# SBUF layout of the on-chip transposed weights (w1T, w2T, a2T, b1T), the jobs that fill them and the matmuls that read them

A Trainium2 kernel in raw Bass, reviewed for correctness before it was run.

## The reference

~~~python
import numpy as np
import jax
import jax.numpy as jnp
def _softmax(x, axis=-1):
    return jax.nn.softmax(x, axis=axis)
def _gelu(x):
    return jax.nn.gelu(x, approximate=True)
def _silu(x):
    return jax.nn.silu(x)
def _sigmoid(x):
    return jax.nn.sigmoid(x)
def _layernorm(x, axis=-1, eps=1e-05):
    m = jnp.mean(x, axis=axis, keepdims=True)
    v = jnp.var(x, axis=axis, keepdims=True)
    return (x - m) / jnp.sqrt(v + eps)
def _scatter_add(tgt, idx, src, axis=0):
    return tgt.at[idx].add(src)
def _segment_sum(src, seg, n):
    return jax.ops.segment_sum(src, seg, n)
kernel_name = 'mk_adaln_ffn_d1_seqx_r4_7a4c13'
def setup_inputs(seed: int=0):
    np.random.seed(seed)
    _w = jnp.asarray
    def _rec_inputs():
        import jax
        import jax.numpy as jnp
        _rk = jax.random.key(seed)
        x = 7.22e-05 + 1 * jax.random.normal(jax.random.fold_in(_rk, 1), (32, 256, 256), jnp.float32)
        _lenS = 256 - jax.random.randint(jax.random.fold_in(_rk, 7), (32,), 0, max(1, 256 // 4) + 1, jnp.int32)
        _lenS2 = 256 - jax.random.randint(jax.random.fold_in(_rk, 8), (32,), 0, max(1, 256 // 4) + 1, jnp.int32)
        fside_BxSxS_0 = 4.13588e-05 + 0.999923 * jax.random.normal(jax.random.fold_in(_rk, 11), (32, 256, 256), jnp.float32)
        itok_B_0_5 = jax.random.randint(jax.random.fold_in(_rk, 12), (32,), 0, 6, jnp.int32)
        return (x, fside_BxSxS_0, itok_B_0_5)
    x, fside_BxSxS_0, itok_B_0_5 = _rec_inputs()
    def _L0_cond_setup():
        import jax, jax.numpy as jnp
        import numpy as np
        B, S, D = (8, 256, 256)
        NUM_STAGES = 6
        key = jax.random.key(seed)
        k1, k2, k3, k4, k5 = jax.random.split(key, 5)
        return {'query': jax.random.normal(k1, (B, S, D), dtype=jnp.float32), 'key': jax.random.normal(k2, (B, S, D), dtype=jnp.float32), 'value': jax.random.normal(k3, (B, S, D), dtype=jnp.float32), 'braak_embed': jax.random.normal(k4, (NUM_STAGES, D), dtype=jnp.float32), 'braak_stages': jax.random.randint(k5, (B,), 0, NUM_STAGES, dtype=jnp.int64)}
    _L0_cond_all = _L0_cond_setup()
    _L0_cond_in = {k: v for k, v in _L0_cond_all.items() if k in ('braak_embed',)}
    del _L0_cond_all
    def _L0_ffn_setup():
        import jax, jax.numpy as jnp
        import numpy as np
        B, S, D, F, E, R, K = (1, 128, 256, 1024, 8, 16, 2)
        SCALING = 32.0 / 16.0
        EPS = 1e-06
        def _forward(x, norm_w, w1, w3, w2, gate_w, a1, b1, a3, b3, a2, b2):
            Bq, Sq, Dq = x.shape
            nx = x * jax.lax.rsqrt(jnp.mean(x * x, axis=-1, keepdims=True) + EPS) * norm_w
            t = nx.reshape(-1, Dq)
            probs = jax.nn.softmax(t @ gate_w.T, axis=-1)
            topw, topi = jax.lax.top_k(probs, K)
            topw = topw / jnp.sum(topw, axis=-1, keepdims=True)
            weights = jnp.sum(jax.nn.one_hot(topi, E, dtype=t.dtype) * topw[..., None], axis=1)
            base1 = t @ w1.T
            base3 = t @ w3.T
            h1 = base1[None] + SCALING * jnp.einsum('etr,efr->etf', jnp.einsum('td,erd->etr', t, a1), b1)
            h3 = base3[None] + SCALING * jnp.einsum('etr,efr->etf', jnp.einsum('td,erd->etr', t, a3), b3)
            act = jax.nn.silu(h1) * h3
            out_e = jnp.einsum('etf,df->etd', act, w2) + SCALING * jnp.einsum('etr,edr->etd', jnp.einsum('etf,erf->etr', act, a2), b2)
            out = jnp.einsum('te,etd->td', weights, out_e)
            return out.reshape(Bq, Sq, Dq)
        key = jax.random.key(seed)
        ks = jax.random.split(key, 12)
        w = lambda k, shape: jax.random.normal(k, shape, dtype=jnp.float32) * 0.02
        return {'x': jax.random.normal(ks[0], (B, S, D), dtype=jnp.float32), 'norm_w': jnp.ones((D,), jnp.float32), 'w1': w(ks[1], (F, D)), 'w3': w(ks[2], (F, D)), 'w2': w(ks[3], (D, F)), 'gate_w': w(ks[4], (E, D)), 'a1': w(ks[5], (E, R, D)), 'b1': w(ks[6], (E, F, R)), 'a3': w(ks[7], (E, R, D)), 'b3': w(ks[8], (E, F, R)), 'a2': w(ks[9], (E, R, F)), 'b2': w(ks[10], (E, D, R))}
    _L0_ffn_all = _L0_ffn_setup()
    _L0_ffn_in = {k: v for k, v in _L0_ffn_all.items() if k in ('norm_w', 'w1', 'w3', 'w2', 'gate_w', 'a1', 'b1', 'a3', 'b3', 'a2', 'b2')}
    del _L0_ffn_all
    return {'x': x, 'fside_BxSxS_0': fside_BxSxS_0, 'itok_B_0_5': itok_B_0_5, 'L0_cond_braak_embed': _L0_cond_in['braak_embed'], 'L0_ffn_norm_w': _L0_ffn_in['norm_w'], 'L0_ffn_w1': _L0_ffn_in['w1'], 'L0_ffn_w3': _L0_ffn_in['w3'], 'L0_ffn_w2': _L0_ffn_in['w2'], 'L0_ffn_gate_w': _L0_ffn_in['gate_w'], 'L0_ffn_a1': _L0_ffn_in['a1'], 'L0_ffn_b1': _L0_ffn_in['b1'], 'L0_ffn_a3': _L0_ffn_in['a3'], 'L0_ffn_b3': _L0_ffn_in['b3'], 'L0_ffn_a2': _L0_ffn_in['a2'], 'L0_ffn_b2': _L0_ffn_in['b2']}
def reference(x, fside_BxSxS_0, itok_B_0_5, L0_cond_braak_embed, L0_ffn_norm_w, L0_ffn_w1, L0_ffn_w3, L0_ffn_w2, L0_ffn_gate_w, L0_ffn_a1, L0_ffn_b1, L0_ffn_a3, L0_ffn_b3, L0_ffn_a2, L0_ffn_b2):
    import jax
    import jax.numpy as jnp
    def _L0_cond_ref(query, key, value, braak_embed, braak_stages):
        import jax, jax.numpy as jnp
        import numpy as np
        B, S, D = (8, 256, 256)
        NUM_STAGES = 6
        bias = braak_embed[braak_stages][..., None]
        q = query + bias
        attn = jnp.einsum('bsd,btd->bst', q, key)
        attn = jax.nn.softmax(attn, axis=-1)
        return jnp.einsum('bst,btd->bsd', attn, value)
    def _L0_ffn_ref(x, norm_w, w1, w3, w2, gate_w, a1, b1, a3, b3, a2, b2):
        import jax, jax.numpy as jnp
        import numpy as np
        B, S, D, F, E, R, K = (1, 128, 256, 1024, 8, 16, 2)
        SCALING = 32.0 / 16.0
        EPS = 1e-06
        def _forward(x, norm_w, w1, w3, w2, gate_w, a1, b1, a3, b3, a2, b2):
            Bq, Sq, Dq = x.shape
            nx = x * jax.lax.rsqrt(jnp.mean(x * x, axis=-1, keepdims=True) + EPS) * norm_w
            t = nx.reshape(-1, Dq)
            probs = jax.nn.softmax(t @ gate_w.T, axis=-1)
            topw, topi = jax.lax.top_k(probs, K)
            topw = topw / jnp.sum(topw, axis=-1, keepdims=True)
            weights = jnp.sum(jax.nn.one_hot(topi, E, dtype=t.dtype) * topw[..., None], axis=1)
            base1 = t @ w1.T
            base3 = t @ w3.T
            h1 = base1[None] + SCALING * jnp.einsum('etr,efr->etf', jnp.einsum('td,erd->etr', t, a1), b1)
            h3 = base3[None] + SCALING * jnp.einsum('etr,efr->etf', jnp.einsum('td,erd->etr', t, a3), b3)
            act = jax.nn.silu(h1) * h3
            out_e = jnp.einsum('etf,df->etd', act, w2) + SCALING * jnp.einsum('etr,edr->etd', jnp.einsum('etf,erf->etr', act, a2), b2)
            out = jnp.einsum('te,etd->td', weights, out_e)
            return out.reshape(Bq, Sq, Dq)
        return _forward(x, norm_w, w1, w3, w2, gate_w, a1, b1, a3, b3, a2, b2)
    x = x + _L0_ffn_ref(_L0_cond_ref(x, fside_BxSxS_0, fside_BxSxS_0, L0_cond_braak_embed, itok_B_0_5), L0_ffn_norm_w, L0_ffn_w1, L0_ffn_w3, L0_ffn_w2, L0_ffn_gate_w, L0_ffn_a1, L0_ffn_b1, L0_ffn_a3, L0_ffn_b3, L0_ffn_a2, L0_ffn_b2)
    return x
_drawn_inputs = setup_inputs
def setup_inputs(seed=0):
    import zlib
    import numpy as np
    out = dict(_drawn_inputs(seed))
    spreads = {'L0_ffn_norm_w': (1.0, 0.6)}
    factors = {'L0_ffn_gate_w': 8.0,
     'L0_ffn_a1': 8.0,
     'L0_ffn_b1': 8.0,
     'L0_ffn_a3': 8.0,
     'L0_ffn_b3': 8.0,
     'L0_ffn_a2': 8.0,
     'L0_ffn_b2': 8.0}
    for name, (base, spread) in spreads.items():
        noise = np.random.default_rng([zlib.crc32(name.encode()), seed]).standard_normal(out[name].shape)
        drawn = base * np.exp(spread * noise) if base else spread * noise
        out[name] = jnp.asarray(drawn.astype(out[name].dtype))
    for name, factor in factors.items():
        out[name] = (out[name] * factor).astype(out[name].dtype)
    return out
~~~

## The kernel before

This version passed the check below.

Parts that the change does not touch are left out, as marked.

~~~python
from contextlib import ExitStack
import concourse.bass as bass
from concourse import mybir
from concourse.alu_op_type import AluOpType as ALU
F32 = mybir.dt.float32
F32R = mybir.dt.float32r
BF16 = mybir.dt.bfloat16
I32 = mybir.dt.int32
ACT = mybir.ActivationFunctionType
AXIS = mybir.AxisListType
P = 128
BATCH, S, D = 32, 256, 256
F, E, R = 1024, 8, 16
STAGES = 6
ER = E * R
SC = S // P
DC = D // P
FC = F // P
TILE = 512
KT = TILE // P
TILES = BATCH * S // TILE
COLS = BATCH * SC
SCALING = 32.0 / 16.0
EPS = 1e-06
RING = 4
S_RING = 3
GROUP = 4
GCOLS = GROUP * SC
RSQRT_SEED = float(0x5F3759DF)
def adaln_moe_ffn(nc, x, side, itok, embed, norm_w, w1, w3, w2, gate_w, a1, b1, a3, b3, a2, b2, out):
    ctx = ExitStack()
    with ctx:
        def sem(name):
            return ctx.enter_context(nc.semaphore(name))
        def sems(name, n):
            return [sem(f"{name}{k}") for k in range(n)]
        def sb(stack, name, shape, dt=F32):
            return stack.enter_context(nc.sbuf_tensor(name, shape, dt))
        bank = [ctx.enter_context(nc.psum_tensor(f"bank{k}", [P, 512], F32)) for k in range(8)]
        t_scratch = nc.dram_tensor("t_scratch", [BATCH * P, DC * S], F32, kind="Internal").ap()
        hot_scratch = nc.dram_tensor("hot_scratch", [2, E, COLS, P], BF16, kind="Internal").ap()
        scale_scratch = nc.dram_tensor("scale_scratch", [2, COLS, P], F32, kind="Internal").ap()
        sb(ctx, "pad_w", [P, 352])
        ident = sb(ctx, "ident", [P, P])
        def split(name, shape, stack=ctx, gaps=(0, 0)):
            parts = []
            for part, words in zip(("_hi", "_lo"), gaps):
                if words:
                    sb(stack, name + part + "_gap", [P, words])
                parts.append(sb(stack, name + part, shape, F32R))
            return tuple(parts)
        w1T = split("w1T", [P, DC, F])
        w3T = split("w3T", [P, DC, F])
        w2T = split("w2T", [P, FC, D], gaps=(16, 24))
        a2T = split("a2T", [P, FC, ER], gaps=(88, 0))
        a13T = split("a13T", [P, DC, 2, ER])
        b1T = split("b1T", [ER, F])
        b3T = split("b3T", [ER, F])
        b2T = split("b2T", [ER, D], gaps=(72, 32))
        sb(ctx, "pad_b2T", [P, 24])
        rank_key = sb(ctx, "rank_key", [P, E])
        stage_id = sb(ctx, "stage_id", [STAGES, 1])
        gateT = sb(ctx, "gateT", [P, DC, E])
        w_first = sb(ctx, "w_first", [P, COLS])
        logits = sb(ctx, "logits", [P, COLS, E])
        mean_sq = sb(ctx, "mean_sq", [P, COLS])
        row_sum = sb(ctx, "row_sum", [P, COLS])
        g_eps = sb(ctx, "g_eps", [P, GCOLS])
        g_logits = sb(ctx, "g_logits", [P, GCOLS, E])
        g_z = sb(ctx, "g_z", [P, GCOLS])
        g_top1 = sb(ctx, "g_top1", [P, GCOLS])
        g_top2 = sb(ctx, "g_top2", [P, GCOLS])
        g_best = sb(ctx, "g_best", [P, GCOLS])
        g_key = sb(ctx, "g_key", [P, GCOLS, E])
        g_hot1 = sb(ctx, "g_hot1", [P, GCOLS, E])
        g_hot2 = sb(ctx, "g_hot2", [P, GCOLS, E])
        g_y = sb(ctx, "g_y", [P, GCOLS])
        g_t = sb(ctx, "g_t", [P, GCOLS])
        hots = sb(ctx, "hots", [P, 2, E, GCOLS])
        scales = sb(ctx, "scales", [P, 2, GCOLS])
# ... lines 81 to 88 left out
        O_STRIDE = P + 32
        GATE = slice(P, P + E)
# ... lines 91 to 97 left out
        b3_by_j = sb(early, "b3_by_j", [P, FC, E, R])
        a1_in = sb(early, "a1_in", [ER, D])
        a3_in = sb(early, "a3_in", [ER, D])
        a2_in = sb(early, "a2_in", [ER, F])
        b2_in = sb(early, "b2_in", [P, DC, E, R])
        x_in = [sb(early, f"x_in{k}", [P, SC, D]) for k in range(RING)]
        kv = [sb(early, f"kv{k}", [P, SC, D]) for k in range(RING)]
        q = [sb(early, f"q{k}", [P, SC, D]) for k in range(2)]
        qT = [split(f"qT{k}", [P, DC * S], early) for k in range(2)]
        kT = [split(f"kT{k}", [P, DC * S], early, ((8, 16), (24, 32))[k]) for k in range(2)]
        sb(early, "pad_kT", [P, 48])
        prob = [sb(early, f"prob{k}", [P, SC, S]) for k in range(2)]
        value = [split(f"value{k}", [P, SC, D], early) for k in range(2)]
        probT = [split(f"probT{k}", [P, SC * S], early, ((16, 16), (32, 48))[k]) for k in range(2)]
        sb(early, "pad_probT", [P, 16])
        oT = [sb(early, f"oT{k}", [P, DC, SC, O_STRIDE]) for k in range(2)]
# ... lines 114 to 221 left out
        br_hi_ready = sem("br_hi_ready")
        down_in_ready = sem("down_in_ready")
        z_done = sem("z_done")
        y_done = sem("y_done")
        z_in_ready = sem("z_in_ready")
        sa_ready = sem("sa_ready")
        last_br_ready = sem("last_br_ready")
        z_a_ready = sem("z_a_ready")
        z_b_ready = sem("z_b_ready")
        z_ready = sem("z_ready")
        z_hi_ready = sem("z_hi_ready")
        z_lo_ready = sem("z_lo_ready")
        y_ready = sem("y_ready")
        y_scaled_ready = sem("y_scaled_ready")
        out_a_ready = sem("out_a_ready")
        out_b_ready = sem("out_b_ready")
        out_block_ready = sem("out_block_ready")
        block = ctx.enter_context(nc.Block())
        def f32(ap):
            return ap.bitcast(F32)
        jobs = []
        def nw_at(c):
            return nw[:, c:c + 1]
        a13_in = (a1_in, a3_in)
        jobs.append(([(128 * (2 * c + w), 128, a13_in[w][:, c * P:(c + 1) * P], ER)
                      for c in range(DC) for w in range(2)],
                     [(256 * c, 256, a13T[0][:, c].rearrange("p w e -> p (w e)"),
                       a13T[1][:, c].rearrange("p w e -> p (w e)"), nw_at(c)) for c in range(DC)]))
        for src, dst in ((w1_in, w1T), (w3_in, w3T)):
            for c in range(DC):
                for j0 in range(0, FC, 4):
                    jobs.append(([(128 * k, 128, src[:, j0 + k, c * P:(c + 1) * P], P) for k in range(4)],
                                 [(0, 512, dst[0][:, c, j0 * P:(j0 + 4) * P],
                                   dst[1][:, c, j0 * P:(j0 + 4) * P], nw_at(c))]))
        W2_JOB = len(jobs)
        for j0 in range(0, FC, 2):
            jobs.append(([(128 * (2 * k + c), 128, w2_in[:, c, j0 + k:F:FC], P)
                          for k in range(2) for c in range(DC)],
                         [(0, 512, w2T[0][:, j0:j0 + 2].rearrange("p j d -> p (j d)"),
                           w2T[1][:, j0:j0 + 2].rearrange("p j d -> p (j d)"), 1.0)]))
        B_JOB = len(jobs)
        for src, dst in ((b1_by_j, b1T), (b3_by_j, b3T)):
            for j0 in range(0, FC, 4):
                jobs.append(([(128 * k, 128, src[:, j0 + k].rearrange("p e r -> p (e r)"), P) for k in range(4)],
                             [(0, 512, dst[0][:, j0 * P:(j0 + 4) * P],
                               dst[1][:, j0 * P:(j0 + 4) * P], SCALING)]))
        A2_JOB = len(jobs)
        for j0 in range(0, FC, 4):
            jobs.append(([(128 * k, 128, a2_in[:, j0 + k:F:FC], ER) for k in range(4)],
                         [(0, 512, a2T[0][:, j0:j0 + 4].rearrange("p j e -> p (j e)"),
                           a2T[1][:, j0:j0 + 4].rearrange("p j e -> p (j e)"), 1.0)]))
        B2_JOB = len(jobs)
        jobs.append(([(128 * c, 128, b2_in[:, c].rearrange("p e r -> p (e r)"), P) for c in range(DC)],
                     [(0, 256, b2T[0][:, :], b2T[1][:, :], SCALING)]))
        JOBS = len(jobs)
        JOBS_PER_STEP = 2
        HEAD_JOBS = 1
        JOB_STEPS = range((JOBS - HEAD_JOBS + JOBS_PER_STEP - 1) // JOBS_PER_STEP)
        B_STEPS = range(3, 5)
        A13_JOB, W1_JOB, W3_JOB = 0, 1, 5
        B_LOADS, GATE_LOADS, A13_LOADS, B2_LOADS = 2, 2, 2, 2
        ROUTE_STEP = JOB_STEPS[-1] + 1
        TILE_LOADS = 16 * 5
        def jobs_of(c):
            first = HEAD_JOBS + JOBS_PER_STEP * c
            return range(first, min(first + JOBS_PER_STEP, JOBS))
        qT_bank, kT_bank, score_bank, probT_bank, o_bank, gate_bank, row_bank, bias_bank = bank
        w_bank = bank[6:8]
        EXTRA_JOB = 3
        def job_bank(n):
            return gate_bank if n == EXTRA_JOB else w_bank[n % 2]
        GATE_STRIDE = P + E
        DVE_BIAS = 4
        ROWS_STEP = ROUTE_STEP + 10
        TILE_STEPS = range(ROWS_STEP + 1, ROWS_STEP + 7)
        T0_STEPS = range(27, 29)
        def group_in(c):
            return c // 2 + 1
        ROUTE_TILES = range(0, TILES - 2, 2)
        def v_order(c):
            return (0, 2, 1, 3) if c == 0 else (0, 1, 2, 3)
        def v_count(c, k):
            return 4 * c + v_order(c).index(k) + 1
        def chunk_no(c, j=0):
            return FC * c + j
        def s_at(c, j):
            k = chunk_no(c, j) % S_RING
            return s_hi[k], s_lo[k]
        def by_half(ap):
            return ap.rearrange("p b d s -> p d b s")
        def of_tile(ap):
            return ap.rearrange("p d (b s) -> p d b s", b=2)
        h1_bank, h3_bank = (bank[0], bank[2]), (bank[1], bank[3])
        y_bank, sa_bank, ba_bank = (bank[4], bank[5]), bank[6], bank[7]
        @block.sync
        def _(sp):
# ... lines 318 to 336 left out
            def store_rows(r):
                sp.wait_ge(rows_copied, r + 1)
                cols = bass.ds(GCOLS * r, GCOLS)
                sp.dma_start(hot_scratch[:, :, cols].rearrange("w e c n -> (w e) c n"), hot_rows[:, :]
                             ).then_inc(rows_stored, 16)
                sp.dma_start(scale_scratch[:, cols], scale_rows[:, :]).then_inc(rows_stored, 16)
            def step(c):
                if c + 3 < BATCH:
# ... lines 345 to 438 left out
            load_x(1)
            def tile(c, routes=False):
                load_tile(c + 1)
                store_out(c - 1)
# ... lines 443 to 454 left out
        def _(pool):
# ... lines 456 to 459 left out
            nc.gpsimd.iota(rank_key[:, :], pattern=[[-1, E]], base=E, channel_multiplier=0,
                           allow_small_or_imprecise_dtypes=True).then_inc(const_ready, 1)
            nc.gpsimd.iota(stage_id[:, :], pattern=[[0, 1]], base=0, channel_multiplier=1,
                           allow_small_or_imprecise_dtypes=True).then_inc(const_ready, 1)
            def value_low(c):
                pool.wait_ge(value_hi_ready, c + 1)
# ... lines 466 to 496 left out
            for c in range(BATCH):
# ... lines 498 to 500 left out
                if c in B_STEPS:
                    src, dst = ((b1_in, b1_by_j), (b3_in, b3_by_j))[c - B_STEPS[0]]
                    pool.wait_ge(b_loaded, 16 * B_LOADS)
                    nc.gpsimd.tensor_copy(dst[:, :, :, :].rearrange("p j e r -> p e j r"),
                                          src[:, :, :].rearrange("p e (j r) -> p e j r", j=FC)
                                          ).then_inc(b_ordered, 1)
            def v_low(c, k):
                pool.wait_ge(v_hi_ready, v_count(c, k))
                nc.gpsimd.tensor_tensor(v_lo[k][:, :], v_full[k][:, :], f32(v_hi[k][:, :]),
                                        ALU.subtract).then_inc(v_lo_ready, 1)
            def add_residual(c):
                half = x_out[c % 2][:, KT // 2:KT, :]
                pool.wait_ge(y_scaled_ready, c + 1)
                pool.wait_ge(x_loaded[c % 2], 16 * (c // 2 + 1))
                nc.gpsimd.tensor_tensor(half, y_scaled[:, :, :], half, ALU.add).then_inc(out_b_ready, 1)
            for k in v_order(0):
                v_low(0, k)
            t_low(1)
            def tile(c):
                for k in v_order(c):
                    v_low(c, k)
                add_residual(c - 1)
                t_low(c + 1)
            for c in range(1, TILES - 1):
                tile(c)
            for k in v_order(TILES - 1):
                v_low(TILES - 1, k)
            add_residual(TILES - 2)
        @block.scalar
        def _(act):
            def weight_high(n):
                act.wait_ge(wT_ready, n + 1)
                for col, cols, hi, lo, scale in jobs[n][1]:
                    last = nc.scalar.activation(hi, job_bank(n)[:, col:col + cols], ACT.Copy, scale=scale)
                last.then_inc(w_hi_ready, 1)
            def qk_high(c):
                act.wait_ge(qkT_ready, c + 1)
                nc.scalar.activation(qT[c % 2][0][:, :], qT_bank[:, :], ACT.Copy).then_inc(qT_hi_ready, 1)
                nc.scalar.activation(kT[c % 2][0][:, :], kT_bank[:, :], ACT.Copy).then_inc(kT_hi_ready, 1)
            def first_qk_high():
                act.wait_ge(kT_ready, 1)
                nc.scalar.activation(kT[0][0][:, :], kT_bank[:, :], ACT.Copy).then_inc(kT_hi_ready, 1)
                act.wait_ge(qkT_ready, 1)
                nc.scalar.activation(qT[0][0][:, :], qT_bank[:, :], ACT.Copy).then_inc(qT_hi_ready, 1)
            def value_high(c):
                act.wait_ge(kv_loaded[c % RING], 16 * (c // RING + 1))
                nc.scalar.activation(value[c % 2][0][:, :, :], kv[c % RING][:, :, :], ACT.Copy
                                     ).then_inc(value_hi_ready, 1)
            def exp(c):
                act.wait_ge(max_ready, c + 1)
                for h in range(SC):
                    last = nc.scalar.activation(prob[c % 2][:, h, :], score_bank[:, h * S:(h + 1) * S], ACT.Exp,
                                                bias=neg_max[c % 2][:, h:h + 1],
                                                accum_out=row_sum[:, SC * c + h:SC * c + h + 1])
                last.then_inc(prob_ready, 1)
            def probT_high(c):
                act.wait_ge(probT_ready, c + 1)
                nc.scalar.activation(probT[c % 2][0][:, :], probT_bank[:, :], ACT.Copy).then_inc(probT_hi_ready, 1)
            def copy_oT(c):
                act.wait_ge(o_ready, c + 1)
                if c >= 2:
                    act.wait_ge(t_stored[c % 2], 16 * (c // 2))
                nc.scalar.activation(oT[c % 2][:, :, :, 0:P].rearrange("p d h s -> p (d h) s"),
                                     o_bank[:, :].rearrange("p (n s) -> p n s", s=P), ACT.Copy).then_inc(oT_copied, 1)
            def exp_gap(r):
                act.wait_ge(gap_ready, r + 1)
                nc.scalar.activation(scales[:, 0, :], g_t[:, :], ACT.Exp).then_inc(rho_ready, 1)
            def copy_rows(r, src, first=False):
                act.wait_ge(rows_ready, r + 1)
                if not first:
                    act.wait_ge(rows_stored, 32 * r)
                nc.scalar.activation(hot_rows[:, :], src[:, 0:P], ACT.Copy)
                nc.scalar.activation(scale_rows[:, :], src[0:2 * GCOLS, P:2 * P], ACT.Copy).then_inc(rows_copied, 1)
            def copy_gate():
                act.wait_ge(gate_wT_ready, 1)
                for c in range(DC):
                    last = nc.scalar.activation(gateT[:, c, :], o_bank[:, c * E:(c + 1) * E], ACT.Copy,
                                                scale=nw_at(c))
                last.then_inc(gate_w_copied, 1)
            def step(c, jobs_here=False):
                if c == 1:
                    exp(c)
# ... lines 583 to 600 left out
            act.dma_start(nw[:, :], norm_w.rearrange("(c p) -> p c", p=P),
                          allow_slow_non_contiguous=True).then_inc(gate_loaded, 16)
            act.dma_start(gate_in[:, :], gate_w).then_inc(gate_loaded, 16)
            first_qk_high()
# ... lines 605 to 615 left out
            def v_high(c, k):
                act.wait_ge(v_ready, v_count(c, k))
                nc.scalar.activation(v_hi[k][:, :], v_full[k][:, :], ACT.Copy).then_inc(v_hi_ready, 1)
            def first_silu(c, j):
                act.wait_ge(h1_first, chunk_no(c, j) + 1)
# ... lines 621 to 624 left out
            def down_high(c, j):
# ... lines 626 to 628 left out
                act.wait_ge(act_br_ready, n + 1)
                nc.scalar.activation(br_hi[j % 2][:, :], act_br[j % 2][:, :], ACT.Copy).then_inc(br_hi_ready, 1)
                act.wait_ge(act_s_ready, n + 1)
                if n >= S_RING:
                    act.wait_ge(y_done, n - S_RING + 1)
                nc.scalar.activation(s_at(c, j)[0][:, :], act_s[j % 2][:, :], ACT.Copy).then_inc(s_hi_ready, 1)
            def z_high(c):
                act.wait_ge(z_ready, c + 1)
                nc.scalar.activation(z_hi[:, :], z_a[:, :], ACT.Copy).then_inc(z_hi_ready, 1)
            def last_z_high(c):
                for h in range(2):
                    act.wait_ge(z_ready, c + h + 1)
                    cols = slice(h * TILE // 2, (h + 1) * TILE // 2)
                    nc.scalar.activation(z_hi[:, cols], z_a[:, cols], ACT.Copy).then_inc(z_hi_ready, 1)
            def scale_y(c):
                act.wait_ge(y_ready, 2 * c + 2)
# ... lines 645 to 648 left out
                last.then_inc(y_scaled_ready, 1)
            def act_tile(c, first=False, last=False, routes=False):
                v_high(c, v_order(c)[0])
                v_high(c, v_order(c)[1])
                if first:
                    copy_oT(BATCH - 1)
                else:
                    second_silu(c - 1, FC - 1)
                    act.wait_ge(h3_second, chunk_no(c))
# ... lines 658 to 679 left out
            def first_t_high(dc):
                act.wait_ge(t_scaled_ready, 1)
                last = nc.scalar.activation(t_hi[0][:, dc].rearrange("p (b s) -> p b s", b=2), t_in[0][:, :, dc],
                                            ACT.Copy)
                if dc == DC - 1:
                    last.then_inc(t_hi_ready, 1)
            copy_rows(0, row_bank, first=True)
            for c in range(ROWS_STEP, BATCH):
                step(c)
                if c - 1 in T0_STEPS:
                    first_t_high(c - 1 - T0_STEPS[0])
            end = TILES - 1
            for c in range(TILES):
                act_tile(c, first=c == 0, last=c == end, routes=c in ROUTE_TILES)
            down_high(end, FC - 1)
            last_z_high(end)
        @block.vector
        def _(dve):
            nc.vector.memset(gram_diag[:, 0, :], 0.0).then_inc(warm_ready, 1)
            dve.wait_ge(itok_loaded, 16)
            dve.wait_ge(const_ready, 4)
            nc.vector.tensor_copy(itok_f[:, :], itok_in[:, :]).then_inc(stage_ready, 1)
            dve.wait_ge(stage_ready, 1)
            nc.vector.tensor_scalar(stage_hot[:, :], itok_f[:, :], stage_id[:, 0:1], None, ALU.is_equal
                                    ).then_inc(stage_ready, 1)
            dve.wait_ge(bias_ready, 1)
            nc.vector.tensor_copy(bias[:, :, :].rearrange("p h b -> p (h b)"), bias_bank[:, 0:SC * BATCH]
                                  ).then_inc(bias_copied, 1)
            dve.wait_ge(bias_copied, 1)
            def weight_low(n):
                dve.wait_ge(w_hi_ready, n + 1)
                for col, cols, hi, lo, scale in jobs[n][1]:
                    last = nc.vector.scalar_tensor_tensor(lo, job_bank(n)[:, col:col + cols], scale, f32(hi),
                                                          ALU.mult, ALU.subtract)
                last.then_inc(w_lo_ready, 1)
            def add_first_bias(c):
                if c >= 2:
                    dve.wait_ge(qkT_ready, c - 1)
                dve.wait_ge(xs_loaded[c], 16)
                for h in range(SC):
                    last = nc.vector.tensor_scalar(q[c % 2][:, h, :], x_in[c][:, h, :], bias[:, h, c:c + 1], None, ALU.add)
                    if c == 0 and h == 0:
                        last.then_inc(q_half_ready, 1)
                last.then_inc(q_ready, 1)
            def qk_low(c):
                dve.wait_ge(qT_hi_ready, c + 1)
                nc.vector.tensor_tensor(qT[c % 2][1][:, :], qT_bank[:, :], f32(qT[c % 2][0][:, :]), ALU.subtract)
                dve.wait_ge(kT_hi_ready, c + 1)
                nc.vector.tensor_tensor(kT[c % 2][1][:, :], kT_bank[:, :], f32(kT[c % 2][0][:, :]), ALU.subtract
                                        ).then_inc(qkT_lo_ready, 1)
            def first_qk_low():
                dve.wait_ge(kT_hi_ready, 1)
                nc.vector.tensor_tensor(kT[0][1][:, :], kT_bank[:, :], f32(kT[0][0][:, :]), ALU.subtract
                                        ).then_inc(kT_lo_ready, 1)
# ... lines 734 to 736 left out
            def row_max(c):
                dve.wait_ge(scores_ready, c + 1)
                nc.vector.tensor_reduce(neg_max[c % 2][:, :], score_bank[:, :].rearrange("p (h t) -> p h t", h=SC),
                                        AXIS.X, ALU.max, negate=True).then_inc(max_ready, 1)
            def probT_low(c):
                dve.wait_ge(probT_hi_ready, c + 1)
                nc.vector.tensor_tensor(probT[c % 2][1][:, :], probT_bank[:, :], f32(probT[c % 2][0][:, :]),
                                        ALU.subtract).then_inc(probT_lo_ready, 1)
            def keep_gate(c):
                dve.wait_ge(gate_ready, c + 1)
                cols = bass.ds(SC * c, SC)
                halves = gate_bank[:, 0:SC * GATE_STRIDE].rearrange("p (h n) -> p h n", h=SC)
                for h in range(SC):
                    nc.vector.scalar_tensor_tensor(gram_diag[:, h, :], halves[:, h, 0:P], 1.0 / D, ident[:, :],
                                                   ALU.mult, ALU.mult, accum_out=mean_sq[:, SC * c + h:SC * c + h + 1])
                nc.vector.tensor_scalar(logits[:, cols, :], halves[:, :, GATE], 1.0, None, ALU.mult
                                        ).then_inc(gate_read, 1)
            ROUTE_OPS = 30
# ... lines 755 to 757 left out
            def bcast(ap):
                return ap.unsqueeze(2).to_broadcast([P, GCOLS, E])
            rank = rank_key[:, :].unsqueeze(1).to_broadcast([P, GCOLS, E])
            def pick_best(r, k, best):
# ... lines 762 to 782 left out
            def route_hot2(r):
                pick_hot(r, 11, g_hot2)
            def route_hots(r, first=False):
                if not first:
                    dve.wait_ge(rows_ready, r)
# ... lines 788 to 819 left out
            def scale_t(c, dc):
                ins = nc.vector.tensor_tensor(t_in[c % 2][:, :, dc, :], t_in[c % 2][:, :, dc, :],
                                              rstd[c % 2][:, :].rearrange("p (b s) -> p b s", b=2), ALU.mult)
                if dc == DC - 1:
                    ins.then_inc(t_scaled_ready, 1)
            def wait_tile(c, buffer_used=True):
                dve.wait_ge(tile_loaded[c % 2], TILE_LOADS * (c // 2 + 1))
                if buffer_used:
                    dve.wait_ge(t_lo_ready, c)
            def load_weight(c, buffer_used=True):
                if buffer_used:
                    dve.wait_ge(out_a_ready, c - 1)
# ... lines 832 to 834 left out
            def beside(c):
# ... lines 836 to 855 left out
                if c == T0_STEPS[0]:
                    wait_tile(0, buffer_used=False)
                    scale_t(0, 0)
                if c == T0_STEPS[1]:
                    scale_t(0, 1)
                    load_weight(0, buffer_used=False)
            def step(c, jobs_here=False):
                if c != 1:
                    row_max(c)
# ... lines 865 to 883 left out
            for n in range(HEAD_JOBS):
                weight_low(n)
            def mask_u(c, first=False):
                dve.wait_ge(u_ready, c + 1)
                if first:
# ... lines 889 to 900 left out
            def second_act(c, j):
# ... lines 902 to 911 left out
                nc.vector.tensor_tensor(act_s[j % 2][:, :], act_a[j % 2][:, :], act_br[j % 2][:, :], ALU.add
                                        ).then_inc(act_s_ready, 1)
            def down_low(c, j, last=False):
                n = chunk_no(c, j)
                dve.wait_ge(br_hi_ready, n + 1)
# ... lines 917 to 924 left out
            def last_mask_z(c):
                dve.wait_ge(z_in_ready, 1)
                nc.vector.tensor_tensor(z_b[:, :], ba_bank[:, :], mask_d[c % 2][:, :], ALU.mult).then_inc(z_b_ready, 1)
                dve.wait_ge(sa_ready, 1)
                halves = [slice(h * TILE // 2, (h + 1) * TILE // 2) for h in range(2)]
                for h, cols in enumerate(halves):
# ... lines 931 to 933 left out
                    dve.wait_ge(z_a_ready, c + h + 1)
                    nc.vector.tensor_tensor(z_a[:, cols], z_a[:, cols], z_b[:, cols], ALU.add).then_inc(z_ready, 1)
                for h, cols in enumerate(halves):
                    dve.wait_ge(z_hi_ready, c + h + 1)
                    nc.vector.tensor_tensor(z_lo[:, cols], z_a[:, cols], f32(z_hi[:, cols]), ALU.subtract
                                            ).then_inc(z_lo_ready, 1)
            def mask_z(c):
                n = c + 1
                dve.wait_ge(z_done, chunk_no(c, FC))
                nc.vector.tensor_tensor(z_b[:, :], ba_bank[:, :], mask_d[c % 2][:, :], ALU.mult).then_inc(z_b_ready, 1)
                nc.vector.tensor_tensor(z_a[:, :], sa_bank[:, :], mask1[c % 2][:, :], ALU.mult).then_inc(z_a_ready, 1)
                dve.wait_ge(z_b_ready, n)
                dve.wait_ge(z_a_ready, n)
# ... lines 947 to 958 left out
            def last_add_residual(c):
                dve.wait_ge(x_loaded[c % 2], 16 * (c // 2 + 1))
                for k in range(KT):
                    dve.wait_ge(y_ready, 2 * c + k // 2 + 1)
                    nc.vector.scalar_tensor_tensor(x_out[c % 2][:, k, :], y_bank[k // 2][:, k % 2 * D:(k % 2 + 1) * D],
                                                   rt[c % 2][:, k:k + 1], x_out[c % 2][:, k, :],
                                                   ALU.mult, ALU.add).then_inc(out_block_ready, 1)
            def dve_tile(c, first=False, last=False, routes=False):
                mask_u(c, first)
                if first:
# ... lines 969 to 1010 left out
        def _(pe):
            def product(dst, w, x_parts, start, stop, grouped=True):
                (w_hi, w_lo), (x_hi, x_lo) = w, x_parts
                nc.tensor.matmul(dst, w_hi, x_hi, start=start, stop=False, skip_group_check=not grouped)
                nc.tensor.matmul(dst, w_hi, x_lo, start=False, stop=False, skip_group_check=not grouped)
                return nc.tensor.matmul(dst, w_lo, x_hi, start=False, stop=stop, skip_group_check=not grouped)
            def at(parts, *index):
                return parts[0][index], parts[1][index]
            ALL = slice(None)
# ... lines 1020 to 1031 left out
            def weight_job(n):
# ... lines 1033 to 1053 left out
                last.then_inc(wT_ready, 1)
            def transpose_seq(src, dst):
                for dc in range(DC):
                    for h in range(SC):
# ... lines 1058 to 1106 left out
            def attend(c):
# ... lines 1108 to 1114 left out
                last.then_inc(o_ready, 1)
            def gate(c, first=False):
                if first:
                    pe.wait_ge(gate_placed, 2)
# ... lines 1119 to 1132 left out
            def transpose_gate():
# ... lines 1134 to 1137 left out
                last.then_inc(gate_wT_ready, 1)
            def step(c, jobs_here=False):
                if c == 0:
                    first_scores()
                else:
                    scores(c)
                if c + 1 < BATCH:
# ... lines 1145 to 1156 left out
                transpose_prob(c)
                if jobs_here and c > 0 and len(jobs_of(c)) == 2:
                    weight_job(jobs_of(c)[1])
            first_transpose_qk()
# ... lines 1161 to 1164 left out
            pe.wait_ge(w_lo_ready, JOBS)
            transpose_rows(0, row_bank)
            for c in range(ROWS_STEP, BATCH):
                step(c)
            def low_rank(c):
                pe.wait_ge(t_lo_ready, c + 1)
                for w, dst in ((0, h1_bank[0]), (1, h3_bank[0])):
                    for dc in range(DC):
                        last = product(dst[:, :], at(a13T, ALL, dc, w), (t_hi[c % 2][:, dc], t_lo[c % 2][:, dc]),
                                       dc == 0, dc == DC - 1)
                last.then_inc(u_ready, 1)
            def first_expert(c, j):
                f = slice(j * P, (j + 1) * P)
                for wT, bT, dst, k, done in ((w1T, b1T, h1_bank[j % 2], 0, h1_first),
                                             (w3T, b3T, h3_bank[j % 2], 1, h3_first)):
                    if j == 0:
                        pe.wait_ge(v_ready, v_count(c, k + 2))
                    for dc in range(DC):
                        product(dst[:, :], at(wT, ALL, dc, f), (t_hi[c % 2][:, dc], t_lo[c % 2][:, dc]), dc == 0, False)
                    if j == 0:
                        pe.wait_ge(v_lo_ready, v_count(c, k))
                    product(dst[:, :], at(bT, ALL, f), (v_hi[k][:, :], v_lo[k][:, :]), False, True).then_inc(done, 1)
            def second_expert(c, j):
                if j == 0:
                    pe.wait_ge(v_lo_ready, 4 * c + 4)
                pe.wait_ge(act_a_ready, chunk_no(c, j) + 1)
                f = slice(j * P, (j + 1) * P)
                for bT, dst, k, done in ((b1T, h1_bank[j % 2], 2, h1_second), (b3T, h3_bank[j % 2], 3, h3_second)):
                    product(dst[:, :], at(bT, ALL, f), (v_hi[k][:, :], v_lo[k][:, :]), False, True, grouped=False
                            ).then_inc(done, 1)
            def y_block(k):
                return y_bank[k // 2][:, k % 2 * D:(k % 2 + 1) * D]
            def down_y(c, j):
                pe.wait_ge(down_in_ready, chunk_no(c, j) + 1)
                for k in range(KT):
                    last = product(y_block(k), at(s_at(c, j), ALL, slice(k * P, (k + 1) * P)),
                                   at(w2T, ALL, j), j == 0 and k % 2 == 0, False, grouped=False)
                last.then_inc(y_done, 1)
            def last_down_z(c, j):
                (hi, lo), (s_high, s_low) = at(a2T, ALL, j), at(s_at(c, j), ALL, ALL)
                pe.wait_ge(last_br_ready, 1)
                product(ba_bank[:, :], (hi, lo), (br_hi[j % 2][:, :], br_lo[j % 2][:, :]), False, True
                        ).then_inc(z_in_ready, 1)
                pe.wait_ge(s_hi_ready, chunk_no(c, j) + 1)
                nc.tensor.matmul(sa_bank[:, :], hi, s_high, start=False, stop=False)
                nc.tensor.matmul(sa_bank[:, :], lo, s_high, start=False, stop=False)
                pe.wait_ge(down_in_ready, chunk_no(c, j) + 1)
                nc.tensor.matmul(sa_bank[:, :], hi, s_low, start=False, stop=True).then_inc(sa_ready, 1)
            def down_z(c, j):
                pe.wait_ge(down_in_ready, chunk_no(c, j) + 1)
                product(sa_bank[:, :], at(a2T, ALL, j), at(s_at(c, j), ALL, ALL), j == 0, j == FC - 1)
                return product(ba_bank[:, :], at(a2T, ALL, j), (br_hi[j % 2][:, :], br_lo[j % 2][:, :]),
                               j == 0, j == FC - 1)
            def finish_y(c, last_tile=False):
                pe.wait_ge(z_lo_ready, c + 1)
                for k in range(KT):
                    if last_tile and k == KT // 2:
                        pe.wait_ge(z_lo_ready, c + 2)
                    last = product(y_block(k), at((z_hi, z_lo), ALL, slice(k * P, (k + 1) * P)),
                                   at(b2T, ALL, ALL), False, True, grouped=False)
                    if k % 2 == 1:
                        last.then_inc(y_ready, 1)
            def wait_y_read(c):
                pe.wait_ge(out_a_ready, c + 1)
                pe.wait_ge(y_scaled_ready, c + 1)
            def pe_tile(c, first=False, last=False, routes=False, routed=False):
                n = chunk_no(c)
                if not first:
                    pe.wait_ge(act_b_ready, n - 1)
                if routed:
                    pe.wait_ge(rows_copied, group_in(c) + 1)
                low_rank(c)
                if first:
                    gate(BATCH - 2)
                    attend(BATCH - 1)
                else:
                    second_expert(c - 1, FC - 1)
                    down_z(c - 1, FC - 2).then_inc(z_done, 1)
# ... lines 1243 to 1279 left out
_INS = ['x', 'fside_BxSxS_0', 'itok_B_0_5', 'L0_cond_braak_embed', 'L0_ffn_norm_w', 'L0_ffn_w1', 'L0_ffn_w3',
        'L0_ffn_w2', 'L0_ffn_gate_w', 'L0_ffn_a1', 'L0_ffn_b1', 'L0_ffn_a3', 'L0_ffn_b3', 'L0_ffn_a2', 'L0_ffn_b2']
def kernel(**inputs):
# ... lines 1283 to 1287 left out
    for name in _INS:
        a = np.ascontiguousarray(inputs[name])
        arrays[f"in_{name}"] = a
        args.append(nc.dram_tensor(f"in_{name}", a.shape, mybir.dt.from_np(a.dtype), kind="ExternalInput").ap())
    args.append(nc.dram_tensor("out_0", (BATCH, S, D), F32, kind="ExternalOutput").ap())
# ... lines 1293 to 1296 left out
~~~

## The change

The change re-lays several resident hi/lo float32r weight tensors in SBUF while leaving their values and all synchronisation alone. The two parts of w1T are interleaved element by element in one tensor, a2T holds four chunks interleaved, b1T holds all eight chunks interleaved, and each w2T chunk row gets eight words of padding. Views obtained by indexing keep the logical shapes of w1T and w2T, `rearrange` puts the chunk dimensions of a2T and b1T ahead of the columns, `shaped` folds the PSUM source to match a three-dimensional destination, and the matmuls pick a chunk by index. The small gap tensors are retuned so that the neighbouring tensors start where the author wants them.

~~~diff
--- before.py
+++ after.py
@@ -48,16 +48,20 @@
                 if words:
                     sb(stack, name + part + "_gap", [P, words])
                 parts.append(sb(stack, name + part, shape, F32R))
             return tuple(parts)
-        w1T = split("w1T", [P, DC, F])
-        w3T = split("w3T", [P, DC, F])
-        w2T = split("w2T", [P, FC, D], gaps=(16, 24))
-        a2T = split("a2T", [P, FC, ER], gaps=(88, 0))
+        w1T_pair = sb(ctx, "w1T_pair", [P, DC, F, 2], F32R)
+        w1T = tuple(w1T_pair[:, :, :, k] for k in range(2))
+        w3T = split("w3T", [P, DC, F], gaps=(4, 0))
+        w2T_rows = split("w2T", [P, FC, D + 8], gaps=(12, 24))
+        w2T = tuple(part[:, :, 0:D] for part in w2T_rows)
+        a2T_rows = split("a2T", [P, FC // 4, ER, 4], gaps=(88, 0))
+        a2T = tuple(part[:, :, :, :].rearrange("p f e i -> p f i e") for part in a2T_rows)
         a13T = split("a13T", [P, DC, 2, ER])
-        b1T = split("b1T", [ER, F])
-        b3T = split("b3T", [ER, F])
-        b2T = split("b2T", [ER, D], gaps=(72, 32))
+        b1T_rows = split("b1T", [ER, P, FC])
+        b1T = tuple(part[:, :, :].rearrange("p c f -> p f c") for part in b1T_rows)
+        b3T = split("b3T", [ER, F], gaps=(2, 0))
+        b2T = split("b2T", [ER, D], gaps=(70, 32))
         sb(ctx, "pad_b2T", [P, 24])
         rank_key = sb(ctx, "rank_key", [P, E])
         stage_id = sb(ctx, "stage_id", [STAGES, 1])
         gateT = sb(ctx, "gateT", [P, DC, E])
@@ -239,8 +243,10 @@
         block = ctx.enter_context(nc.Block())
         def f32(ap):
             return ap.bitcast(F32)
         jobs = []
+        def shaped(src, like):
+            return src if len(like.shape) == 2 else src.rearrange("p (i e) -> p i e", i=like.shape[1])
         def nw_at(c):
             return nw[:, c:c + 1]
         a13_in = (a1_in, a3_in)
         jobs.append(([(128 * (2 * c + w), 128, a13_in[w][:, c * P:(c + 1) * P], ER)
@@ -256,21 +262,20 @@
         W2_JOB = len(jobs)
         for j0 in range(0, FC, 2):
             jobs.append(([(128 * (2 * k + c), 128, w2_in[:, c, j0 + k:F:FC], P)
                           for k in range(2) for c in range(DC)],
-                         [(0, 512, w2T[0][:, j0:j0 + 2].rearrange("p j d -> p (j d)"),
-                           w2T[1][:, j0:j0 + 2].rearrange("p j d -> p (j d)"), 1.0)]))
+                         [(256 * k, 256, w2T[0][:, j0 + k], w2T[1][:, j0 + k], 1.0) for k in range(2)]))
         B_JOB = len(jobs)
         for src, dst in ((b1_by_j, b1T), (b3_by_j, b3T)):
             for j0 in range(0, FC, 4):
-                jobs.append(([(128 * k, 128, src[:, j0 + k].rearrange("p e r -> p (e r)"), P) for k in range(4)],
-                             [(0, 512, dst[0][:, j0 * P:(j0 + 4) * P],
-                               dst[1][:, j0 * P:(j0 + 4) * P], SCALING)]))
+                places = ([(0, 512, dst[0][:, j0:j0 + 4], dst[1][:, j0:j0 + 4], SCALING)]
+                          if dst is b1T else [(0, 512, dst[0][:, j0 * P:(j0 + 4) * P],
+                                               dst[1][:, j0 * P:(j0 + 4) * P], SCALING)])
+                jobs.append(([(128 * k, 128, src[:, j0 + k].rearrange("p e r -> p (e r)"), P) for k in range(4)], places))
         A2_JOB = len(jobs)
         for j0 in range(0, FC, 4):
             jobs.append(([(128 * k, 128, a2_in[:, j0 + k:F:FC], ER) for k in range(4)],
-                         [(0, 512, a2T[0][:, j0:j0 + 4].rearrange("p j e -> p (j e)"),
-                           a2T[1][:, j0:j0 + 4].rearrange("p j e -> p (j e)"), 1.0)]))
+                         [(0, 512, a2T[0][:, j0 // 4], a2T[1][:, j0 // 4], 1.0)]))
         B2_JOB = len(jobs)
         jobs.append(([(128 * c, 128, b2_in[:, c].rearrange("p e r -> p (e r)"), P) for c in range(DC)],
                      [(0, 256, b2T[0][:, :], b2T[1][:, :], SCALING)]))
         JOBS = len(jobs)
@@ -530,9 +535,9 @@
         def _(act):
             def weight_high(n):
                 act.wait_ge(wT_ready, n + 1)
                 for col, cols, hi, lo, scale in jobs[n][1]:
-                    last = nc.scalar.activation(hi, job_bank(n)[:, col:col + cols], ACT.Copy, scale=scale)
+                    last = nc.scalar.activation(hi, shaped(job_bank(n)[:, col:col + cols], hi), ACT.Copy, scale=scale)
                 last.then_inc(w_hi_ready, 1)
             def qk_high(c):
                 act.wait_ge(qkT_ready, c + 1)
                 nc.scalar.activation(qT[c % 2][0][:, :], qT_bank[:, :], ACT.Copy).then_inc(qT_hi_ready, 1)
@@ -708,9 +713,9 @@
             dve.wait_ge(bias_copied, 1)
             def weight_low(n):
                 dve.wait_ge(w_hi_ready, n + 1)
                 for col, cols, hi, lo, scale in jobs[n][1]:
-                    last = nc.vector.scalar_tensor_tensor(lo, job_bank(n)[:, col:col + cols], scale, f32(hi),
+                    last = nc.vector.scalar_tensor_tensor(lo, shaped(job_bank(n)[:, col:col + cols], lo), scale, f32(hi),
                                                           ALU.mult, ALU.subtract)
                 last.then_inc(w_lo_ready, 1)
             def add_first_bias(c):
                 if c >= 2:
@@ -1182,16 +1187,16 @@
                     for dc in range(DC):
                         product(dst[:, :], at(wT, ALL, dc, f), (t_hi[c % 2][:, dc], t_lo[c % 2][:, dc]), dc == 0, False)
                     if j == 0:
                         pe.wait_ge(v_lo_ready, v_count(c, k))
-                    product(dst[:, :], at(bT, ALL, f), (v_hi[k][:, :], v_lo[k][:, :]), False, True).then_inc(done, 1)
+                    product(dst[:, :], at(bT, ALL, j if bT is b1T else f), (v_hi[k][:, :], v_lo[k][:, :]), False, True).then_inc(done, 1)
             def second_expert(c, j):
                 if j == 0:
                     pe.wait_ge(v_lo_ready, 4 * c + 4)
                 pe.wait_ge(act_a_ready, chunk_no(c, j) + 1)
                 f = slice(j * P, (j + 1) * P)
                 for bT, dst, k, done in ((b1T, h1_bank[j % 2], 2, h1_second), (b3T, h3_bank[j % 2], 3, h3_second)):
-                    product(dst[:, :], at(bT, ALL, f), (v_hi[k][:, :], v_lo[k][:, :]), False, True, grouped=False
+                    product(dst[:, :], at(bT, ALL, j if bT is b1T else f), (v_hi[k][:, :], v_lo[k][:, :]), False, True, grouped=False
                             ).then_inc(done, 1)
             def y_block(k):
                 return y_bank[k // 2][:, k % 2 * D:(k % 2 + 1) * D]
             def down_y(c, j):
@@ -1200,9 +1205,9 @@
                     last = product(y_block(k), at(s_at(c, j), ALL, slice(k * P, (k + 1) * P)),
                                    at(w2T, ALL, j), j == 0 and k % 2 == 0, False, grouped=False)
                 last.then_inc(y_done, 1)
             def last_down_z(c, j):
-                (hi, lo), (s_high, s_low) = at(a2T, ALL, j), at(s_at(c, j), ALL, ALL)
+                (hi, lo), (s_high, s_low) = at(a2T, ALL, j // 4, j % 4), at(s_at(c, j), ALL, ALL)
                 pe.wait_ge(last_br_ready, 1)
                 product(ba_bank[:, :], (hi, lo), (br_hi[j % 2][:, :], br_lo[j % 2][:, :]), False, True
                         ).then_inc(z_in_ready, 1)
                 pe.wait_ge(s_hi_ready, chunk_no(c, j) + 1)
@@ -1211,10 +1216,10 @@
                 pe.wait_ge(down_in_ready, chunk_no(c, j) + 1)
                 nc.tensor.matmul(sa_bank[:, :], hi, s_low, start=False, stop=True).then_inc(sa_ready, 1)
             def down_z(c, j):
                 pe.wait_ge(down_in_ready, chunk_no(c, j) + 1)
-                product(sa_bank[:, :], at(a2T, ALL, j), at(s_at(c, j), ALL, ALL), j == 0, j == FC - 1)
-                return product(ba_bank[:, :], at(a2T, ALL, j), (br_hi[j % 2][:, :], br_lo[j % 2][:, :]),
+                product(sa_bank[:, :], at(a2T, ALL, j // 4, j % 4), at(s_at(c, j), ALL, ALL), j == 0, j == FC - 1)
+                return product(ba_bank[:, :], at(a2T, ALL, j // 4, j % 4), (br_hi[j % 2][:, :], br_lo[j % 2][:, :]),
                                j == 0, j == FC - 1)
             def finish_y(c, last_tile=False):
                 pe.wait_ge(z_lo_ready, c + 1)
                 for k in range(KT):
~~~

## The check

The check is the build for the chip, then a run in the instruction-level simulator with its race detector on. The run must end, and the outputs must be finite and agree with the reference within bounds. The ways it can end:

A. it passes
B. a data race: two accesses to the same memory (SBUF, PSUM or DRAM) that nothing orders, a PSUM bank conflict among them
C. a semaphore race: a wait that different increments can meet, or an increment or clear that is not ordered with a wait and can change what the wait sees
D. deadlock or hang: instructions wait on each other for ever, whether the build finds the cycle, the simulator stops, or the run times out
E. NaN or inf turns up in an output or on the way
F. wrong values: finite, but they differ from the reference by more than the check allows
G. a read of memory that was never written or still holds another tile's data, or an access out of bounds
H. the build refuses the kernel: no space, an operand or instruction that the hardware rules do not allow, or a check of the builder such as low-precision accumulation
I. the chip stops the program with an error

## The review, before the run

**b1T indexing.** The tensor is `[ER, P, FC]`, viewed as `p f c`. A job writes `dst[0][:, j0:j0 + 4]`, shape [128, 4, 128] with steps 1 and 8. The PSUM source has chunk `j0+k` at column 128k, and `shaped` folds it as `p (i e) -> p i e` with i=4, so chunk and column agree. Readers use `at(bT, ALL, j if bT is b1T else f)`, which gives [128, 128] with step 8. `is` compares the same tuple object in all three loops. Both `first_expert` and `second_expert` are updated.

**a2T indexing.** `[P, 2, ER, 4]` is viewed as `p f i e`. Job j0 fills `[:, j0 // 4]`, and chunk j is read at `(j // 4, j % 4)`. All three visible reads are updated: one in `last_down_z` and two in `down_z`.

**w1T.** `w1T_pair[:, :, :, k]` has shape [P, 2, 1024] with step 2. Existing indexing `(:, c, j0*P:(j0+4)*P)` and `(ALL, dc, f)` still fits. hi and lo never share an element.

**w2T.** Each job now has two places, `256*k` to `w2T[0][:, j0 + k]`. Sources sit at `128*(2k+c)`, so columns 256k to 256k+255 are chunk j0+k with both halves of D in order. The eight pad words per row are never written, and the moving operand reads only 0:D. No uninitialised read results.

**Semaphore counts.** A w2 job issues two instructions on ScalarE and two on VectorE, but only `last` increments, once per job, as the a13 job already did. `JOBS` stays 4+4+4+2+2+2+1+1 = 20. `w_hi_ready`, `w_lo_ready` and `pe.wait_ge(w_lo_ready, JOBS)` therefore keep their counts. No wait was added, so no new cycle can form.

**PSUM.** VectorE reads a job bank only after `w_hi_ready`, which follows both ScalarE reads. Bank alternation is untouched.

**Races.** Within a job, the hi write precedes the hi read and lo write through `w_hi_ready`. Between w1 jobs, the interleaved ranges are disjoint 1024-word blocks. The two a2 jobs use separate 512-word blocks.

b1T is different. Jobs 13 and 14 fall in the same step (1+2·6 and 2+2·6). Job 14 writes f 4..7 of every 8-word group on ScalarE, possibly while VectorE still reads f 0..3 for job 13. The words are disjoint, so there is no true overlap. Only a detector that compares bounding ranges would object.

**Space.** w1T, a2T and b1T keep their size. w2T grows by 2·8·8 = 128 words. The gap pairs 4+12 and 2+70 equal the old 16 and 72. Net growth in declared sizes is 512 bytes per partition. The visible tensors, plus the inputs implied by their uses, come to roughly 195 KiB. The Trainium skill's SBUF page gives about 208 KiB usable, so this should fit, although some allocations are not shown. Tensors that reuse the early region after it is released should move by the same base offset, so their overlap pattern should hold.

**Operand rules.** Stationary float32r operands now step 2, 4 or 8 elements; the visible float32r operands used before were contiguous. The partition step is still one row and starts are 4-byte aligned, which meets the element-alignment rule on the SBUF page. The moving operands remain contiguous: w2T, b2T, t, v, br and s. `f32(hi)` is a same-size bitcast of a strided view. `scalar_tensor_tensor` gets at most two free dimensions. All writers of these tensors still write float32r.

**Numerics.** The same products run in the same order, and the same rounding splits hi and lo.

The least trusted place is the strided float32r stationary operand, where a builder rule on step could refuse it. The interleaved b1T hi writes come next.

Chances: A 82%, B 5%, C 1%, D 1%, E 1%, F 2%, G 1%, H 6%, I 1%.
Forecast: A.

## The result

The version passed the check.

## An earlier try

An earlier version of this change was refused by the build:

~~~text
AssertionError: matmul: the stationary operand (lhsT) lowers to [[1024, 128], [1, 4], [4, 32]], which must be a [K, M] pattern with exactly one free dimension (got 3 dims including the partition dim); slice or rearrange lhsT so its free dims merge (the compiler back end: "RHS AP can only have one free dimension")
  line 1279, in _: pe_tile(c, first=c == 0, last=c == end, routes=c in ROUTE_TILES, routed=c - 1 in ROUTE_TILES)
  line 1248, in pe_tile: first_expert(c, 0)
  line 1191, in first_expert: product(dst[:, :], at(bT, ALL, j if bT is b1T else f), (v_hi[k][:, :], v_lo[k][:, :]), False, True).then_inc(done, 1)
  line 1019, in product: nc.tensor.matmul(dst, w_hi, x_hi, start=start, stop=False, skip_group_check=not grouped)
~~~

From that version to this one:

~~~diff
--- before.py
+++ after.py
@@ -48,23 +48,23 @@
                 if words:
                     sb(stack, name + part + "_gap", [P, words])
                 parts.append(sb(stack, name + part, shape, F32R))
             return tuple(parts)
         w1T_pair = sb(ctx, "w1T_pair", [P, DC, F, 2], F32R)
         w1T = tuple(w1T_pair[:, :, :, k] for k in range(2))
         w3T = split("w3T", [P, DC, F], gaps=(4, 0))
         w2T_rows = split("w2T", [P, FC, D + 8], gaps=(12, 24))
         w2T = tuple(part[:, :, 0:D] for part in w2T_rows)
-        a2T_rows = split("a2T", [P, FC, ER + 16], gaps=(88, 0))
-        a2T = tuple(part[:, :, :].rearrange("p f (i e) -> p f i e", i=4)[:, :, :, 0:ER // 4] for part in a2T_rows)
+        a2T_rows = split("a2T", [P, FC // 4, ER, 4], gaps=(88, 0))
+        a2T = tuple(part[:, :, :, :].rearrange("p f e i -> p f i e") for part in a2T_rows)
         a13T = split("a13T", [P, DC, 2, ER])
-        b1T_rows = split("b1T", [ER, F])
-        b1T = tuple(part[:, :].rearrange("p (f c i) -> p f i c", f=FC, i=4) for part in b1T_rows)
+        b1T_rows = split("b1T", [ER, P, FC])
+        b1T = tuple(part[:, :, :].rearrange("p c f -> p f c") for part in b1T_rows)
         b3T = split("b3T", [ER, F], gaps=(2, 0))
         b2T = split("b2T", [ER, D], gaps=(70, 32))
         sb(ctx, "pad_b2T", [P, 24])
         rank_key = sb(ctx, "rank_key", [P, E])
         stage_id = sb(ctx, "stage_id", [STAGES, 1])
         gateT = sb(ctx, "gateT", [P, DC, E])
         w_first = sb(ctx, "w_first", [P, COLS])
         logits = sb(ctx, "logits", [P, COLS, E])
         mean_sq = sb(ctx, "mean_sq", [P, COLS])
@@ -261,26 +261,26 @@
                                    dst[1][:, c, j0 * P:(j0 + 4) * P], nw_at(c))]))
         W2_JOB = len(jobs)
         for j0 in range(0, FC, 2):
             jobs.append(([(128 * (2 * k + c), 128, w2_in[:, c, j0 + k:F:FC], P)
                           for k in range(2) for c in range(DC)],
                          [(256 * k, 256, w2T[0][:, j0 + k], w2T[1][:, j0 + k], 1.0) for k in range(2)]))
         B_JOB = len(jobs)
         for src, dst in ((b1_by_j, b1T), (b3_by_j, b3T)):
             for j0 in range(0, FC, 4):
-                places = ([(128 * k, 128, dst[0][:, j0 + k], dst[1][:, j0 + k], SCALING) for k in range(4)]
+                places = ([(0, 512, dst[0][:, j0:j0 + 4], dst[1][:, j0:j0 + 4], SCALING)]
                           if dst is b1T else [(0, 512, dst[0][:, j0 * P:(j0 + 4) * P],
                                                dst[1][:, j0 * P:(j0 + 4) * P], SCALING)])
                 jobs.append(([(128 * k, 128, src[:, j0 + k].rearrange("p e r -> p (e r)"), P) for k in range(4)], places))
         A2_JOB = len(jobs)
         for j0 in range(0, FC, 4):
             jobs.append(([(128 * k, 128, a2_in[:, j0 + k:F:FC], ER) for k in range(4)],
-                         [(128 * k, 128, a2T[0][:, j0 + k], a2T[1][:, j0 + k], 1.0) for k in range(4)]))
+                         [(0, 512, a2T[0][:, j0 // 4], a2T[1][:, j0 // 4], 1.0)]))
         B2_JOB = len(jobs)
         jobs.append(([(128 * c, 128, b2_in[:, c].rearrange("p e r -> p (e r)"), P) for c in range(DC)],
                      [(0, 256, b2T[0][:, :], b2T[1][:, :], SCALING)]))
         JOBS = len(jobs)
         JOBS_PER_STEP = 2
         HEAD_JOBS = 1
         JOB_STEPS = range((JOBS - HEAD_JOBS + JOBS_PER_STEP - 1) // JOBS_PER_STEP)
         B_STEPS = range(3, 5)
         A13_JOB, W1_JOB, W3_JOB = 0, 1, 5
@@ -1200,31 +1200,31 @@
             def y_block(k):
                 return y_bank[k // 2][:, k % 2 * D:(k % 2 + 1) * D]
             def down_y(c, j):
                 pe.wait_ge(down_in_ready, chunk_no(c, j) + 1)
                 for k in range(KT):
                     last = product(y_block(k), at(s_at(c, j), ALL, slice(k * P, (k + 1) * P)),
                                    at(w2T, ALL, j), j == 0 and k % 2 == 0, False, grouped=False)
                 last.then_inc(y_done, 1)
             def last_down_z(c, j):
-                (hi, lo), (s_high, s_low) = at(a2T, ALL, j), at(s_at(c, j), ALL, ALL)
+                (hi, lo), (s_high, s_low) = at(a2T, ALL, j // 4, j % 4), at(s_at(c, j), ALL, ALL)
                 pe.wait_ge(last_br_ready, 1)
                 product(ba_bank[:, :], (hi, lo), (br_hi[j % 2][:, :], br_lo[j % 2][:, :]), False, True
                         ).then_inc(z_in_ready, 1)
                 pe.wait_ge(s_hi_ready, chunk_no(c, j) + 1)
                 nc.tensor.matmul(sa_bank[:, :], hi, s_high, start=False, stop=False)
                 nc.tensor.matmul(sa_bank[:, :], lo, s_high, start=False, stop=False)
                 pe.wait_ge(down_in_ready, chunk_no(c, j) + 1)
                 nc.tensor.matmul(sa_bank[:, :], hi, s_low, start=False, stop=True).then_inc(sa_ready, 1)
             def down_z(c, j):
                 pe.wait_ge(down_in_ready, chunk_no(c, j) + 1)
-                product(sa_bank[:, :], at(a2T, ALL, j), at(s_at(c, j), ALL, ALL), j == 0, j == FC - 1)
-                return product(ba_bank[:, :], at(a2T, ALL, j), (br_hi[j % 2][:, :], br_lo[j % 2][:, :]),
+                product(sa_bank[:, :], at(a2T, ALL, j // 4, j % 4), at(s_at(c, j), ALL, ALL), j == 0, j == FC - 1)
+                return product(ba_bank[:, :], at(a2T, ALL, j // 4, j % 4), (br_hi[j % 2][:, :], br_lo[j % 2][:, :]),
                                j == 0, j == FC - 1)
             def finish_y(c, last_tile=False):
                 pe.wait_ge(z_lo_ready, c + 1)
                 for k in range(KT):
                     if last_tile and k == KT // 2:
                         pe.wait_ge(z_lo_ready, c + 2)
                     last = product(y_block(k), at((z_hi, z_lo), ALL, slice(k * P, (k + 1) * P)),
                                    at(b2T, ALL, ALL), False, True, grouped=False)
                     if k % 2 == 1:
~~~

## Which parts matter

Each of these was run through the same check:

- the change without its part at lines 52 to 59 (from `w1T = split("w1T", [P, DC, F])`) of the kernel before: was refused by the build ("AssertionError: activation free size mismatch: AP[0] has 4 elements per partition, AP[1] has 512 elements per partition /   line 530, in adaln_moe_ffn: @block.scalar /   line 610, in _: step(c, c in JOB_STEPS)")
- the change without its part at lines 1186 to 1193 (from `product(dst[:, :], at(bT, ALL, f), (v_hi[k][:, :], v_lo[k][:, :]), Fal`) of the kernel before: was refused by the build ("IndexError: slice (Some(0), Some(128), None) for dimension 1 is out of range [0, 8] for [128, 8, 128] /   line 1279, in _: pe_tile(c, first=c == 0, last=c == end, routes=c in ROUTE_TILES, routed=c - 1 in ROUTE_TILES) /   line 1248, in pe_tile: first_expert(c, 0)")

## Why

The change moves words in SBUF and leaves the arithmetic, the order of the jobs and matmuls, and the waits as they were; each w2 job's writes are split in two. It holds because every writer and reader shown of a re-laid tensor fits the new layout, and because each stationary operand still lowers to one free dimension.

**Stationary patterns.** This is where the earlier try failed. It viewed b1T as `"p (f c i) -> p f i c"`, so one chunk was the pattern `[[1024, 128], [1, 4], [4, 32]]`. A step of 1 taken 4 times and then a step of 4 taken 32 times cannot merge. The build refused it: the pattern must have "exactly one free dimension".

The new b1T is `[ER, P, FC]`. `b1T[k][:, j]` fixes f and leaves 128 columns at step 8, which is one free dimension. The new a2T is `[P, FC // 4, ER, 4]`. Indexing `j // 4, j % 4` fixes two dimensions and leaves 128 columns at step 4. A w1T part read at `ALL, dc, f` has 128 columns at step 2.

**Layout and jobs together.** Without the new declarations the build stopped with "AP[0] has 4 elements per partition, AP[1] has 512". On the old `[ER, F]` tensor, `dst[0][:, j0:j0 + 4]` is four words, while the PSUM source is 512 columns. In the passing version that slice is [128, 4, 128], and `shaped` folds the source with `"p (i e) -> p i e"`. Chunk `j0 + k`, placed at column 128k, then lands in index k. Writing `"p (e i)"` there would keep the shapes and mix the chunks, which points to finite wrong values (not run).

**Readers.** With the expert products left at `at(bT, ALL, f)`, the build raised an IndexError: slice 0 to 128 on a dimension of 8. The selector `j if bT is b1T else f` cures this, because the loop tuples hold the same `b1T` object. Had a2T kept `at(a2T, ALL, j)`, j = 0 would leave two free dimensions, the form already refused, and j = 2 would index past 2 (not run).

**Order on interleaved words.** ScalarE writes hi and increments `w_hi_ready`. VectorE waits `dve.wait_ge(w_hi_ready, n + 1)` before it reads hi and writes lo. In w1T the two parts alternate word by word, but no word belongs to both.

Jobs 13 and 14 both run in job step 6. They write f 0 to 3 and f 4 to 7 of every eight-word group of b1T. Nothing needs to order them against each other, since their words are disjoint, and the race detector raised nothing.

**Counts.** There are 1+4+4+4+2+2+2+1 = 20 jobs, as before. A w2 job now has two places, but only `last` increments, so `pe.wait_ge(w_lo_ready, JOBS)` still sees 20. Moving the increment inside the loop would make the counts run ahead of the jobs (not run).

**Padding and space.** The pads of w2T are never read, because `w2T` is cut to `0:D` for writers and readers alike. Growth in declared sizes is 2·8·8 = 128 words per partition, since the gaps 4+12 and 2+70 repeat the old 16 and 72. The build accepted the allocation.

**Not settled.** No run isolates the w1T pairing, the w2T padding, the retuned gaps or the a2T readers, each apart from the rest. Nothing shown tells whether the new layout is faster.

## On a chip

The simulator pass does not show what strided float32r weight reads cost on a chip. The Trainium skill's SBUF page gives 16-byte cachelines with a penalty for each new line, and b1T now steps 32 bytes per column and a2T 16, but no measurement of float32r weight loads at such steps is shown. Values should not depend on the step as far as the code goes; nothing shown confirms it on hardware.

## The review in hindsight

The forecast was right. The deciding step was tracing writer and reader of each re-laid tensor to the same word: "so chunk and column agree" for b1T, and the finding that all three a2T reads use `(j // 4, j % 4)`. The two left-out-part runs confirm for b1T that the new jobs need the new declaration and that the new declaration needs the new readers.

The review also distrusted the right operand, the strided float32r stationary one. Its stated reason was "a builder rule on step could refuse it". The rule that the build applied to the earlier try concerns the number of free dimensions, not the step. The review wrote "[128, 128] with step 8" for b1T, which already satisfies that rule, and it gave step 4 for a2T, where two indices are fixed and 128 columns remain. It did not state the count of free dimensions; the rule itself is shown in the earlier try's message, so some doubt on H was reasonable before the run.

The race suspicion about jobs 13 and 14 was worked out well: the step was counted and the words shown disjoint. The doubt about a detector that compares bounding ranges remained open there, and the pass closed it for this kernel.

The space argument relied on a rough total of about 195 KiB with some allocations not shown. The firmer part of it was the growth in declared sizes, 512 bytes per partition.

## What to carry to other kernels

When a weight layout changes, lower each stationary operand by hand to [step, count] pairs: outside the DoubleRow modes, after the partition dimension exactly one free dimension may remain, and a constant step above 1 was accepted here at 2, 4 and 8. Then pair every writer and every reader with the new shape; in the two runs with a part left out, old b1T readers on the new shape and new b1T jobs on the old shape stopped at the build, but other mismatches need not. A permutation that keeps the shapes would pass those shape checks (not run), so check the order inside each `rearrange` by following one chunk from its PSUM column to its index.
